# A change to a kernel

A Trainium2 kernel in Tile. Each change is traced through the code before it is run; then its result is given, and at the end why.

## The inputs

From the reference program:

~~~python
kernel_name = 'mk_hybrid_d1_jaxref_r8_3c020f'
~~~

The reference program's inputs, by name, type and shape:

~~~text
L0_attn_a_hidden_states: float32 [4, 512, 128]
L0_attn_a_rms1_w: float32 [128]
L0_attn_a_rms2_w: float32 [128]
L0_attn_a_in_proj_w: float32 [128, 512]
L0_attn_a_conv_w: float32 [256, 1, 4]
L0_attn_a_conv_b: float32 [256]
L0_attn_a_x_proj_w: float32 [256, 96]
L0_attn_a_dt_proj_w: float32 [64, 256]
L0_attn_a_dt_proj_b: float32 [256]
L0_attn_a_A_log: float32 [256, 16]
L0_attn_a_D_skip: float32 [256]
L0_attn_a_out_proj_w: float32 [256, 128]
L0_attn_a_router_w: float32 [128, 8]
L0_attn_a_Wg: float32 [8, 128, 512]
L0_attn_a_Wu: float32 [8, 128, 512]
L0_attn_a_Wd: float32 [8, 512, 128]
L0_attn_b_W_dq: float32 [64, 128]
L0_attn_b_W_uq: float32 [128, 64]
L0_attn_b_W_dkv: float32 [64, 128]
L0_attn_b_W_uk: float32 [128, 64]
L0_attn_b_W_uv: float32 [128, 64]
L0_attn_b_W_o: float32 [128, 128]
L0_ffn_w_gate: int32 [384, 128]
L0_ffn_w_up: int32 [384, 128]
L0_ffn_w_down: int32 [128, 384]
~~~

## The kernel

This version passes the check below. Parts that the changes do not touch are left out, as marked.

~~~python
from contextlib import ExitStack
import concourse.bass as bass
import concourse.tile as tile
from concourse import mybir
from concourse.masks import make_identity
from concourse._compat import with_exitstack
F32 = mybir.dt.float32
I32 = mybir.dt.int32
BF16 = mybir.dt.bfloat16
AF = mybir.ActivationFunctionType
ALU = mybir.AluOpType
AX = mybir.AxisListType
PSUM = bass.MemoryType.PSUM
P = 128
B, L, C = 4, 512, 128
NT = L // P
EI, NS, KW, DTR = 256, 16, 4, 64
NE = EI // P
NEXP, FF = 8, 512
NFC = FF // P
HID = 384
NHC = HID // P
# ... lines 23 to 29 stand in the diff
@with_exitstack
def block_kernel(ctx, tc, x, rms1_w, rms2_w, in_proj_w, conv_w, conv_b, x_proj_w,
                 dt_proj_w, dt_proj_b, A_log, D_skip, out_proj_w, router_w, Wg, Wu, Wd,
                 W_dq, W_dqT, W_uqT, W_dkvT, W_uk, W_uv, W_oT, w_gateT, w_upT, w_downT, out):
    nc = tc.nc
    const = ctx.enter_context(tc.tile_pool(name="const", bufs=1))
    keep = ctx.enter_context(tc.tile_pool(name="keep", bufs=B))
    small = ctx.enter_context(tc.tile_pool(name="small", bufs=4))
    xs = []
    for b in range(B):
        xt = keep.tile([P, NT, C], F32, tag="x", name=f"x{b}")
        nc.sync.dma_start(xt, x[b].rearrange("(t p) c -> p t c", p=P))
        xs.append(xt)
    def load(name, shape, src, eng=None, dt=F32, pool=const):
# ... lines 44 to 50 left out
    cb = load("cb", [P, NE, 1], column(conv_b, NE), nc.scalar)
# ... lines 52 to 54 left out
    A = load("A", [P, NE, NS], A_log.rearrange("(c p) n -> p c n", p=P), nc.scalar)
    Dk = load("Dk", [P, NE, 1], column(D_skip, NE), nc.scalar)
    w_op = load("w_op", [P, NE, C], out_proj_w.rearrange("(c p) m -> p c m", p=P))
    r2w = load("r2w", [P, 1, 1], column(rms2_w, 1))
# ... lines 59 to 62 left out
    w_dq = load("w_dq", [KVL, C], W_dq)
    w_uq = load("w_uq", [KVL, C], W_uqT)
    w_uk = load("w_uk", [P, KVL], W_uk)
    w_uv = load("w_uv", [P, KVL], W_uv)
    w_o = load("w_o", [P, C], W_oT)
    ident = const.tile([P, P], F32, tag="ident", name="ident")
# ... lines 69 to 95 left out
    before = const.tile([P, P], BF16, tag="before", name="before")
# ... lines 97 to 100 left out
    NTG = NT * len(GROUPS[0])
    NTILES = 2 * NTG + NEXP - 1
    ROWS = NTG * P
# ... lines 104 to 116 left out
    fwg = const.tile([P, HID], F32, tag="fwg", name="fwg")
    fwu = const.tile([P, HID], F32, tag="fwu", name="fwu")
# ... lines 119 to 128 left out
        for _ in range(3):
# ... lines 130 to 159 left out
    def transposed(ps, dst, src, scale=None):
        pt = ps.tile([P, L], F32, tag="mm", name="pt")
# ... lines 162 to 173 left out
    place = {b: (g, i) for g, seqs in enumerate(GROUPS) for i, b in enumerate(seqs)}
    dram0 = ctx.enter_context(tc.tile_pool(name="m_dram", bufs=1, space=bass.MemoryType.DRAM))
    sorted_x = [
        dram0.tile([NEXP * ROWS, C], F32, tag=f"xg{g}", name=f"xg{g}") for g in range(len(GROUPS))
    ]
    sorted_y = [
        dram0.tile([NTILES * P, C], F32, tag=f"yg{g}", name=f"yg{g}") for g in range(len(GROUPS))
    ]
    ps = ctx.enter_context(tc.tile_pool(name="ps_m", bufs=1, space=PSUM))
    ps_s = ctx.enter_context(tc.tile_pool(name="ps_s", bufs=2, space=PSUM))
    wt = ctx.enter_context(tc.tile_pool(name="tiles", bufs=2))
    def tmp(name, shape, dt=F32, n=P):
        return wt.tile([n] + shape, dt, tag=name, name=name)
    taken = {}
    def number(b):
        hit = hits[b]
        both = tmp("both", [NT, NEXP], BF16)
        nc.vector.tensor_tensor(both, hit[:, :, 0], hit[:, :, 1], ALU.add)
        pr = ps.tile([P, 2, NT, NEXP], F32, tag="mm", name="prank")
        for i, m in enumerate((before, ones)):
            nc.tensor.matmul(
                pr[:, i].rearrange("p j e -> p (j e)"), m, both.rearrange("p j e -> p (j e)"),
                start=True, stop=True,
            )
        tot = tmp("ctot", [NEXP, NT])
        nc.vector.tensor_copy(tot, pr[:, 1].rearrange("p j e -> p e j"))
        inc = tmp("cinc", [NEXP, NT])
        nc.vector.tensor_tensor_scan(
            inc.rearrange("p e j -> p (e j)"), restart.rearrange("p e j -> p (e j)"),
            tot.rearrange("p e j -> p (e j)"), 0.0, ALU.mult, ALU.add,
        )
        g, at = place[b]
        free = region if at == 0 else taken[g]
        taken[g] = end = tmp("cend", [NEXP])
        nc.vector.tensor_tensor(end, free, inc[:, :, NT - 1], ALU.add)
        nc.vector.tensor_tensor(inc, inc, tot, ALU.subtract)
        nc.vector.tensor_tensor(
            inc, inc, free.unsqueeze(2).to_broadcast([P, NEXP, NT]), ALU.add
        )
        row = tmp("crow", [NT, NEXP])
        nc.vector.tensor_tensor(row, inc.rearrange("p e j -> p j e"), pr[:, 0], ALU.add)
        rows2 = tmp("crows", [NT, 2, NEXP])
        nc.vector.tensor_tensor(
            rows2, hit, row.unsqueeze(2).to_broadcast([P, NT, 2, NEXP]), ALU.mult
        )
        rowf = tmp("crowf", [NT, 2])
        nc.vector.tensor_reduce(rowf, rows2, AX.X, ALU.add)
        nc.vector.tensor_copy(rows[b], rowf)
    def scatter(b):
        g = place[b][0]
        for t in range(NT):
            for k in range(2):
                done = nc.gpsimd.indirect_dma_start(
                    sorted_x[g], bass.IndirectOffsetOnAxis(ap=rows[b][:, t, k : k + 1], axis=0),
                    hs[b][:, t, :], None,
                ).ins
                tc.declare_no_dep(done, group=f"rows{g}", reason="no two tokens have the same row")
                tc.add_to_no_dep_group(f"rows{g}", done)
                yield
    def plan(g):
# ... lines 234 to 244 left out
        for b in GROUPS[g]:
# ... lines 246 to 251 left out
            nc.vector.tensor_reduce(off, by, AX.X, ALU.add)
            nc.vector.tensor_tensor(rows_y[b], off, rows[b], ALU.add)
        ge = tmp("cge", [NTILES, NEXP], F32, 1)
        wide = [1, NTILES, NEXP]
        nc.vector.tensor_tensor(
            ge, tile_f[0:1].unsqueeze(2).to_broadcast(wide),
            ends[0:1].unsqueeze(1).to_broadcast(wide),
            ALU.is_ge,
        )
        of = tmp("cof", [NTILES], F32, 1)
        nc.vector.tensor_reduce(of, ge, AX.X, ALU.add)
        nc.vector.tensor_scalar(of, of, float(NEXP - 1), None, ALU.min)
        nc.vector.tensor_tensor(ge, ge, tiles[0:1].unsqueeze(1).to_broadcast(wide), ALU.mult)
        at = tmp("cat", [NTILES], F32, 1)
        nc.vector.tensor_reduce(at, ge, AX.X, ALU.add)
        nc.vector.tensor_tensor(at, tile_f[0:1], at, ALU.subtract)
        nc.vector.tensor_scalar(at, at, float(P), float(ROWS - P), ALU.mult, ALU.min)
        nc.vector.scalar_tensor_tensor(at, of, float(ROWS), at, ALU.mult, ALU.add)
        both = tmp("cplan", [2, NTILES], I32, 1)
# ... lines 271 to 313 stand in the diff
        for t in range(NT):
            for k in range(2):
                yk = wt.tile([P, C], F32, tag="yk", name="yk", bufs=4)
                nc.gpsimd.indirect_dma_start(
                    yk, None, sorted_y[g],
                    bass.IndirectOffsetOnAxis(ap=rows_y[b][:, t, k : k + 1], axis=0),
                )
                nc.vector.scalar_tensor_tensor(
                    base[b][:, t, :], yk, gates[b][:, t, k : k + 1], base[b][:, t, :],
                    ALU.mult, ALU.add,
                )
                yield
    class Queue:
        def __init__(self):
            self.streams = []
        def add(self, *gens):
            self.streams += gens
        def step(self, n=1):
            while n and self.streams:
                if next(self.streams[0], self) is self:
                    self.streams.pop(0)
                else:
# ... lines 336 to 341 stand in the diff
    with ExitStack() as first:
        w1 = first.enter_context(tc.tile_pool(name="s1", bufs=1))
        w2 = first.enter_context(tc.tile_pool(name="s2", bufs=2))
        w3 = first.enter_context(tc.tile_pool(name="s3", bufs=3))
        dram1 = first.enter_context(tc.tile_pool(name="s_dram", bufs=2, space=bass.MemoryType.DRAM))
        ps_x = first.enter_context(tc.tile_pool(name="ps_x", bufs=1, space=PSUM))
        ps_b = first.enter_context(tc.tile_pool(name="ps_b", bufs=1, space=PSUM))
        ps_y = first.enter_context(tc.tile_pool(name="ps_y", bufs=1, space=PSUM))
        h0, xi, sz, dt, bc, c_d, delta, du = {}, {}, {}, {}, {}, {}, {}, {}
        w_k = w1.tile([P, KW, EI], F32, tag="w_k", name="w_k")
        cwb = w3.tile([P, EI, KW], F32, tag="hst", name="cwb", bufs=2)
        nc.scalar.dma_start(cwb, conv_w.rearrange("e o k -> o e k").to_broadcast([P, EI, KW]))
        for k in range(KW):
            nc.vector.tensor_tensor(w_k[:, k, :], w_in[:, 0:EI], cwb[:, :, k], ALU.mult)
        w_bc = w1.tile([P, NE, 3, 2 * NS], F32, tag="w_bc", name="w_bc")
        nc.vector.tensor_copy(
            w_bc, w_xp[:, :, DTR:].unsqueeze(2).to_broadcast([P, NE, 3, 2 * NS])
        )
        pick32 = w1.tile([96, 2 * NS], F32, tag="pick32", name="pick32")
# ... lines 361 to 363 left out
        pick = w1.tile([96, 2 * NS], BF16, tag="pick", name="pick")
        nc.vector.tensor_copy(pick, pick32)
        hT = w1.tile([P, L + KW - 1], F32, tag="hT", name="hT")
        nc.gpsimd.memset(hT[:, 0 : KW - 1], 0.0)
        decays = []
        for i in range(3):
            da = w1.tile([P, NE, L], F32, tag=f"da{i}", name=f"da{i}")
# ... lines 371 to 393 left out
        integers("sp_y", (w_gateT, w_upT), (fwg, fwu))
        integers("sp_r", (w_downT.rearrange("(c p) m -> p c m", p=P),), (fwd,))
        zero = w3.tile([P, NE * L], F32, tag="hst", name="zero", bufs=2)
        nc.gpsimd.memset(zero, 0.0)
        for xg in sorted_x:
            nc.sync.dma_start(
                xg.rearrange("(p k r) c -> p k (r c)", p=P, k=NEXP * ROWS // P // 8),
                zero.unsqueeze(1).to_broadcast([P, NEXP * ROWS // P // 8, NE * L]),
            )
        def front(b):
            h0[b] = h = w2.tile([P, NT, C], F32, tag="h0", name=f"h0_{b}")
            hn = w1.tile([P, NT, C], F32, tag="hn", name="hn")
            for to, r in ((hn, r01), (h, r0)):
                for t in range(NT):
                    i = b * NT + t
                    nc.vector.tensor_scalar(
                        to[:, t, :], xs[b][:, t, :], mv0[:, b, t, 0:1], r[:, i : i + 1],
                        ALU.subtract, ALU.mult,
                    )
            transposed(ps, hT[:, KW - 1 :], hn, r1w[:, 0, :])
# ... lines 414 to 429 stand in the diff
                nc.scalar.activation(sz[b][:, e, :], pm, AF.Silu)
            yield
            pm = ps.tile([P, L], F32, tag="mm", name="pdt")
            for e in range(NE):
                nc.tensor.matmul(
                    pm[0:DTR, :], w_xp[:, e, 0:DTR], xi[b][:, e, :],
                    start=(e == 0), stop=(e == NE - 1),
                )
            dt[b] = w1.tile([DTR, L], F32, tag="dt", name="dt")
            nc.scalar.copy(dt[b], pm[0:DTR, :])
            pm = ps.tile([P, L], F32, tag="mm", name="pbc")
            for e in range(NE):
                nc.tensor.matmul(
                    pm[0:96, :], w_bc[:, e].rearrange("p g n -> p (g n)"), xi[b][:, e, :],
                    start=(e == 0), stop=(e == NE - 1),
                )
            bc[b] = w2.tile([96, L], BF16, tag="bc", name=f"bc_{b}")
            rest = w1.tile([96, L], F32, tag="bc_rest", name="bc_rest")
            mid = w1.tile([96, L], BF16, tag="bc_mid", name="bc_mid")
# ... lines 449 to 467 stand in the diff
                nc.scalar.activation(y[:, e, :], pd, AF.Abs, bias=dtb[:, e, :])
# ... lines 469 to 526 stand in the diff
                    nc.tensor.matmul(
                        po[:, t, :], y[:, e, t * P : (t + 1) * P], w_op[:, e, :],
                        start=(e == 0), stop=(e == NE - 1),
                    )
            h2 = w2.tile([P, NT, C], F32, tag="h2", name="h2")
# ... lines 532 to 547 stand in the diff
                return a.to_broadcast([P, NT, NEXP])
            lg = tmp("lg")
            nc.vector.tensor_copy(lg, pl)
            best = tmp("best", 1)
            ez = tmp("ez")
            key = tmp("key")
            first = tmp("first", 1)
            sel, hot = (hits[b][:, :, k, :] for k in range(2))
            ranks = rank.unsqueeze(1).to_broadcast([P, NT, NEXP])
            nc.vector.tensor_reduce(best[:, :, 0], lg, AX.X, ALU.max)
            nc.vector.tensor_tensor(ez, lg, wide(best), ALU.subtract)
            nc.scalar.activation(ez, ez, AF.Exp)
            for k, hit in enumerate((sel, hot)):
                if k:
                    nc.vector.tensor_reduce(best[:, :, 0], lg, AX.X, ALU.max)
                nc.vector.tensor_tensor(key, lg, wide(best), ALU.is_equal)
                nc.vector.tensor_tensor(key, key, ranks, ALU.mult)
                nc.vector.tensor_reduce(first[:, :, 0], key, AX.X, ALU.max)
                nc.vector.tensor_tensor(hit, key, wide(first), ALU.is_equal)
                if not k:
                    nc.vector.scalar_tensor_tensor(lg, hit, -BIG, lg, ALU.mult, ALU.add)
            tot = tmp("tot", 1)
            nc.vector.tensor_reduce(tot[:, :, 0], ez, AX.X, ALU.add)
            nc.vector.reciprocal(gates[b][:, :, 0:1], tot)
            nc.vector.tensor_tensor(ez, ez, hot, ALU.mult)
            nc.vector.tensor_reduce(tot[:, :, 0], ez, AX.X, ALU.add)
# ... lines 574 to 596 stand in the diff
            layernorm(xn, src)
            xT = w1.tile([P, L], F32, tag="xT", name="xT")
# ... lines 599 to 614 stand in the diff
                    nc.tensor.matmul(
                        pd[:, t, :], hT[:, f, t * P : (t + 1) * P], fwd[:, f, :],
# ... lines 617 to 642 stand in the diff
            nc.sync.dma_start(
# ... lines 644 to 653 stand in the diff
            nc.vector.tensor_copy(parts[1], rest)
            late.tensor_tensor(parts[2], rest, parts[1], ALU.subtract)
        stores = {}
        def project(b):
            xn = w1.tile([P, NT, C], F32, tag="xn", name="axn")
            layernorm(xn, xs[b])
            yield
            xT = w1.tile([P, L], F32, tag="xT", name="axT")
            transposed(ps, xT, xn)
            pq = ps.tile([P, L], F32, tag="mm", name="pq")
            nc.tensor.matmul(pq, w_qk, xT, start=True, stop=True)
            qk = w2.tile([P, L], F32, tag="qk", name="qk")
            nc.scalar.copy(qk, pq)
            yield
            for rows in (slice(0, KVL), slice(KVL, P)):
                pq = ps.tile([P, L], F32, tag="mm", name="pu")
                nc.tensor.matmul(pq, w_up[rows, :], qk[rows, :], start=True, stop=True)
                parts = w2.tile([P, 3, L], BF16, tag="parts", name="parts")
                rest = w2.tile([P, L], F32, tag="rest", name="rest")
                three([parts[:, i, :] for i in range(3)], pq, rest, nc.scalar.copy, nc.gpsimd)
                if rows.start == 0:
                    q_d = dram.tile([3, HS, NH, L], BF16, tag="q_d", name="q_d")
                    nc.sync.dma_start(q_d.rearrange("j d h l -> (d h) j l"), parts)
                else:
                    k_d = dram.tile([3, 3, HS, NH, L], BF16, tag="k_d", name="k_d")
                    for j in range(3):
                        nc.sync.dma_start(k_d[:, j].rearrange("i d h l -> (d h) i l"), parts)
                yield
            stores[b] = q_d, k_d, qk
        def values(b):
            va, qk = vs[b % 2], stores[b][2]
            pv = ps.tile([P, NT, C], F32, tag="mm", name="pv")
            for t in range(NT):
                nc.tensor.matmul(
                    pv[:, t, :], qk[KVL:P, t * P : (t + 1) * P], veff[KVL:P, :], start=True, stop=True
                )
            nc.vector.tensor_copy(
                va[:, :, 0 : NH * (HS + 1)].rearrange("p t (h r) -> p t h r", h=NH)[:, :, :, 0:HS],
                pv.rearrange("p t (h d) -> p t h d", d=HS),
            )
        def fill(u):
            b, h0 = u // 2, (u % 2) * NU
            q_d, k_d, _ = stores[b]
            for i in range(3):
                at = slice(3 * HS * i, 3 * HS * (i + 1))
                for stack, of in ((qs[u % 3], q_d), (ks[u % 3], k_d[i])):
                    nc.sync.dma_start(
                        stack[at], of[:, :, h0 : h0 + NU, :].rearrange("j d h l -> (j d) h l")
                    )
        def maxima(u):
            q, k = qs[u % 3], ks[u % 3]
            mx = w2.tile([P, NT, NU], F32, tag="mx", name="mx")
            for t in range(NT):
# ... lines 707 to 713 stand in the diff
                            sc[:, c : c + w], q[0:NP9, h, t * P : w], k[0:NP9, h, 0:w],
                            start=(h == h0), stop=False, skip_group_check=True,
                        )
                    nc.tensor.matmul(
                        sc[:, 0 : n * w].rearrange("p (h k) -> p h k", k=w)[:, :, t * P : w],
                        identb, maskq.unsqueeze(1).to_broadcast([P, n, P]),
                        start=False, stop=True, skip_group_check=True,
                    )
                    nc.vector.tensor_reduce(
                        mx[:, t, h0 : h0 + n],
                        sc[:, 0 : n * w].rearrange("p (h k) -> p h k", k=w), AX.X, ALU.max,
                    )
                    yield
            parts = w2.tile([P, NT, 3, NU], BF16, tag="mparts", name="mparts")
            rest = w2.tile([P, NT, NU], F32, tag="mrest", name="mrest")
# ... lines 729 to 735 stand in the diff
                )
            mT = w2.tile([3 * NU, L], BF16, tag="mT", name="mT")
            nc.vector.tensor_copy(mT, pm)
            m_d = dram.tile([3, NU, L], BF16, tag="m_d", name="m_d")
            nc.sync.dma_start(m_d.rearrange("i h l -> (i h) l"), mT)
            nc.sync.dma_start(q[NP9 : NP9 + 3, :, :], m_d)
        scale = float(HS) ** -0.5
        tiles, sums = {}, {}
        yn = {}
        def exps(G):
            u, h0 = G // 2, 4 * (G % 2)
            q, k = qs[u % 3], ks[u % 3]
            tiles[G] = got = [{} for _ in range(4)]
# ... lines 749 to 753 left out
            ):
                pt = ps_t.tile([P, L], F32, tag="st", name="st")
# ... lines 756 to 764 left out
                n, step = len(blocks), blocks[-1][2] // P or 1
# ... lines 766 to 770 left out
                nc.scalar.activation(p, pt, AF.Exp, scale=scale)
                yield
        def weigh(G):
            b, g = divmod(G, NG)
            got = tiles.pop(G)
            po = ps_o.tile([P, L], F32, tag="po", name="po")
            for kt in range(NT):
                for j in range(4):
                    nc.tensor.matmul(
                        po[32 * j : 32 * j + 32, kt * P : L], vs[b % 2][:, kt, (4 * g + j) * (HS + 1) : (4 * g + j) * (HS + 1) + 32],
                        got[j][kt], start=(kt == 0), stop=(kt == NT - 1),
                    )
                yield
            sums[G] = yT = w2.tile([P, L], F32, tag="ayT", name="ayT")
            nc.scalar.copy(yT, po)
            yield
        def divide(G):
            b, g = divmod(G, NG)
# ... lines 789 to 795 stand in the diff
                )
            rec = w2.tile([P, NT, 4, 1], F32, tag="rec", name="rec")
            nc.vector.reciprocal(rec, pt[:, :, :, HS : HS + 1])
            nc.vector.tensor_tensor(
                yn[b][:, :, 4 * g : 4 * g + 4, :],
                rec.to_broadcast([P, NT, 4, HS]), pt[:, :, :, 0:HS], ALU.mult,
            )
            if g == NG - 1:
                nc.gpsimd.tensor_tensor(
                    base[b], xs[b], yn.pop(b).rearrange("p t h d -> p t (h d)"), ALU.add
                )
        def last(b):
            o = w1.tile([P, NT, C], F32, tag="o", name="o")
            yield from ffn(base[b], o)
            nc.sync.dma_start(out[b].rearrange("(t p) c -> p t c", p=P), o)
        def first_ffn(b):
            yield from ffn(base[b], xs[b])
        def run(*gens):
            gens = list(gens)
            while gens:
                for g in list(gens):
                    if next(g, gens) is gens:
                        gens.remove(g)
        def chain(*gens):
            for g in gens:
                yield from g
        def times(n, gen):
            while True:
                for _ in range(n):
                    if next(gen, times) is times:
                        return
                yield
        def steps(queue, n):
            for _ in range(n):
                queue.step()
                yield
        def group(G, more, extra):
            streams = []
            if G < 2 * UNITS:
                streams.append(exps(G))
            if 1 <= G <= 2 * UNITS:
                streams.append(weigh(G - 1))
            step = 0
            while streams:
                for g in list(streams):
                    if next(g, streams) is streams:
                        streams.remove(g)
                for _ in range(1 + step % 2):
                    next(more, None)
                if step % 2 == 1:
                    extra.step()
# ... lines 847 to 867 stand in the diff
                filled += 1
            if u < UNITS and u % 2 == 0:
                values(u // 2)
            more = maxima(u + 1) if u + 1 < UNITS else iter(())
            for G in (2 * u, 2 * u + 1):
                group(G, more, work)
            run(more)
        work.empty()
        run(last(B - 1))
# ... lines 877 to 907 left out
def kernel(**inputs):
# ... lines 909 to 915 left out
    for name, of, flip in _INS:
# ... lines 917 to 919 left out
        args.append(nc.dram_tensor(f"in_{name}_dram", a.shape, _mybir.dt.from_np(a.dtype), kind="ExternalInput").ap())
    args.append(nc.dram_tensor("out_0_dram", (B, L, C), F32, kind="ExternalOutput").ap())
# ... lines 922 to 925 left out
~~~

## The check

Each version is built for the chip and then run in the instruction-level simulator with its race detector on. The run must end, and the outputs must be finite and agree with the reference within bounds. A version can fail by a data race, a semaphore race, a deadlock, NaN or inf, wrong values, a read of memory that it has not written, or a refusal by the build. The simulator fills memory that was never written with NaN and refuses most reads of bytes that still belong to an earlier tile. Tile gives a tile its slot at its first write; tiles of one tag take their slots in the order in which the code first writes them, while other ready work may be reordered; a deadlock over slots is found when the kernel is built. The race detector takes semaphore waits and drains, with what follows from them, as order. Queue order serves between TensorE's matmuls and transposes, except in the row-tile case below; on another engine it does not order a compute instruction's write after an earlier compute instruction's read, whatever the distance. It also counts as data races, when nothing orders them, two engines on one PSUM bank and 32-partition quadrant, reads included; two matmuls from different row tiles of one tiling mode into one bank and quadrant; and two Pool instructions in which different Q7 cores both read or both write the same 16 partitions, the cores being counted from each operand's start partition. A wait on an engine's compute instruction covers its earlier compute instructions. Most reads of SBUF or PSUM bytes last written under another tensor's name are refused, padding included.

## Change 1, to the kernel above

~~~diff
--- before.py
+++ after.py
@@ -23,7 +23,7 @@
 NH, HS, KVL = 16, 8, 64
 NG = 4
 EPS = 1e-5
-WBUFS = 2
+WBUFS = 3
 PBUFS = 12
 GROUPS = [[0, 1], [2, 3]]
 BIG = 3.0e38
@@ -271,43 +271,60 @@
         nc.vector.tensor_copy(both[:, 0], of)
         nc.vector.tensor_copy(both[:, 1], at)
         return both
+    def halved(dst, th, g, other):
+        nc.vector.scalar_tensor_tensor(th, th, 1.0, g, ALU.add, ALU.mult)
+        nc.vector.scalar_tensor_tensor(dst, th, 0.5, other, ALU.mult, ALU.mult)
     def experts(g):
         both = plan(g)
         yield
-        for i in range(NTILES):
-            e = nc.sync.value_load(both[0:1, 0, i : i + 1], min_val=0, max_val=NEXP - 1)
-            at = nc.sync.value_load(both[0:1, 1, i : i + 1], min_val=0, max_val=NEXP * ROWS - P)
-            xt = wt.tile([P, C], F32, tag="xt", name="xt", bufs=3)
-            nc.sync.dma_start(xt, sorted_x[g][bass.ds(at, P), :])
-            wgu = wt.tile([P, 2, FF], F32, tag="wgu", name="wgu", bufs=WBUFS)
-            wd = wt.tile([P, NFC, C], F32, tag="wd", name="wd", bufs=WBUFS)
-            nc.sync.dma_start(wgu[:, 0, :], Wg[bass.ds(e, 1)].rearrange("o p f -> p (o f)"))
-            nc.sync.dma_start(wgu[:, 1, :], Wu[bass.ds(e, 1)].rearrange("o p f -> p (o f)"))
-            nc.sync.dma_start(wd, Wd[bass.ds(e, 1)].rearrange("o (c p) m -> p (o c) m", p=P))
-            pt = ps.tile([P, P], F32, tag="mm", name="mpt")
-            nc.tensor.transpose(pt, xt, ident)
-            xT = wt.tile([P, P], F32, tag="xTm", name="xTm", bufs=3)
-            nc.scalar.activation(xT, pt, AF.Copy, scale=r2w[:, 0, :])
-            pgu = []
-            for k in range(2):
-                pp = ps_s.tile([P, NFC, P], F32, tag="sc", name=("mpg", "mpu")[k])
+        xT, wgu, wd, hidden = {}, {}, {}, {}
+        for i in range(NTILES + 2):
+            if i < NTILES:
+                e = nc.sync.value_load(both[0:1, 0, i : i + 1], min_val=0, max_val=NEXP - 1)
+                at = nc.sync.value_load(
+                    both[0:1, 1, i : i + 1], min_val=0, max_val=NEXP * ROWS - P
+                )
+                xt = wt.tile([P, C], F32, tag="xt", name="xt", bufs=3)
+                nc.sync.dma_start(xt, sorted_x[g][bass.ds(at, P), :])
+                wgu[i] = w = wt.tile([P, 2, FF], F32, tag="wgu", name="wgu", bufs=WBUFS)
+                nc.sync.dma_start(w[:, 0, :], Wg[bass.ds(e, 1)].rearrange("o p f -> p (o f)"))
+                nc.sync.dma_start(w[:, 1, :], Wu[bass.ds(e, 1)].rearrange("o p f -> p (o f)"))
+                wd[i] = wt.tile([P, NFC, C], F32, tag="wd", name="wd", bufs=WBUFS)
+                nc.sync.dma_start(
+                    wd[i], Wd[bass.ds(e, 1)].rearrange("o (c p) m -> p (o c) m", p=P)
+                )
+            if i >= 2:
+                th, pg, pu = hidden.pop(i - 2)
+                hT = wt.tile([P, NFC, P], F32, tag="mh", name="mh")
+                halved(hT, th, pg, pu)
+            if i < NTILES:
+                pt = ps.tile([P, P], F32, tag="mm", name="mpt")
+                nc.tensor.transpose(pt, xt, ident)
+                xT[i] = wt.tile([P, P], F32, tag="xTm", name="xTm", bufs=3)
+                nc.scalar.activation(xT[i], pt, AF.Copy, scale=r2w[:, 0, :])
+            if 1 <= i <= NTILES:
+                x, w = xT.pop(i - 1), wgu.pop(i - 1)
+                pgu = []
+                for k in range(2):
+                    pp = ps_s.tile([P, NFC, P], F32, tag="sc", name=("mpg", "mpu")[k])
+                    for f in range(NFC):
+                        nc.tensor.matmul(
+                            pp[:, f, :], w[:, k, f * P : (f + 1) * P], x, start=True, stop=True
+                        )
+                    pgu.append(pp)
+                th = wt.tile([P, NFC, P], F32, tag="thm", name="thm")
+                nc.scalar.activation(th, pgu[0], AF.Tanh, scale=0.5)
+                hidden[i - 1] = th, *pgu
+            if i >= 2:
+                w = wd.pop(i - 2)
+                pd = ps.tile([P, P], F32, tag="mm", name="mpd")
                 for f in range(NFC):
                     nc.tensor.matmul(
-                        pp[:, f, :], wgu[:, k, f * P : (f + 1) * P], xT, start=True, stop=True
+                        pd, hT[:, f, :], w[:, f, :], start=(f == 0), stop=(f == NFC - 1)
                     )
-                pgu.append(pp)
-            sg = wt.tile([P, NFC, P], F32, tag="sgm", name="sgm")
-            nc.scalar.activation(sg, pgu[0], AF.Silu)
-            hT = wt.tile([P, NFC, P], F32, tag="mh", name="mh")
-            nc.vector.tensor_tensor(hT, sg, pgu[1], ALU.mult)
-            pd = ps.tile([P, P], F32, tag="mm", name="mpd")
-            for f in range(NFC):
-                nc.tensor.matmul(
-                    pd, hT[:, f, :], wd[:, f, :], start=(f == 0), stop=(f == NFC - 1)
-                )
-            y = wt.tile([P, C], F32, tag="ym", name="ym")
-            nc.scalar.copy(y, pd)
-            nc.sync.dma_start(sorted_y[g][i * P : (i + 1) * P, :], y)
+                y = wt.tile([P, C], F32, tag="ym", name="ym")
+                nc.scalar.copy(y, pd)
+                nc.sync.dma_start(sorted_y[g][(i - 2) * P : (i - 1) * P, :], y)
             yield
     def combine(b):
         g = place[b][0]
@@ -336,6 +353,27 @@
                     n -= 1
         def empty(self):
             self.step(1 << 20)
+    w_up = const.tile([P, C], F32, tag="w_up", name="w_up")
+    by_head = w_up.rearrange("p (d h) -> p h d", h=NH)
+    nc.vector.tensor_copy(by_head[0:KVL], w_uq.rearrange("p (h d) -> p h d", d=HS))
+    pk = ps.tile([P, L], F32, tag="mm", name="pk")
+    nc.tensor.matmul(pk[:, 0:C], w_uq, w_dq, start=True, stop=True)
+    m1 = const.tile([P, C], F32, tag="m1", name="m1")
+    nc.vector.tensor_copy(m1, pk[:, 0:C])
+    pk = ps.tile([P, L], F32, tag="mm", name="pk")
+    nc.tensor.matmul(pk[KVL:P, 0:C], w_uk, m1, start=True, stop=True)
+    nc.vector.tensor_copy(
+        by_head[KVL:P], pk[KVL:P, 0:C].rearrange("p (h d) -> p h d", d=HS)
+    )
+    pk = ps.tile([P, L], F32, tag="mm", name="pk")
+    nc.tensor.matmul(pk[KVL:P, 0:C], w_uv, w_o, start=True, stop=True)
+    veff = const.tile([P, C], F32, tag="veff", name="veff")
+    nc.vector.tensor_copy(veff[KVL:P, :], pk[KVL:P, 0:C])
+    vs = []
+    for i in range(2):
+        va = const.tile([P, NT, NH * (HS + 1) + 32], F32, tag=f"va{i}", name=f"va{i}")
+        nc.gpsimd.memset(va, 1.0)
+        vs.append(va)
     nc.scalar.activation(A, A, AF.Exp)
     nc.vector.tensor_scalar(A, A, -1.0, None, ALU.mult)
     work = Queue()
@@ -414,16 +452,22 @@
             yield
             xi[b] = w2.tile([P, NE, L], F32, tag="xi", name=f"xi_{b}")
             sz[b] = w2.tile([P, NE, L], F32, tag="sz", name=f"sz_{b}")
+            pms = []
             for e in range(NE):
-                pm = ps.tile([P, L], F32, tag="mm", name="pm")
+                pm = ps_s.tile([P, L], F32, tag="sc", name="pm")
                 for k in range(KW):
                     nc.tensor.matmul(
                         pm, w_k[:, k, e * P : (e + 1) * P], hT[:, k : k + L],
                         start=(k == 0), stop=(k == KW - 1),
                     )
-                nc.scalar.activation(xi[b][:, e, :], pm, AF.Silu, bias=cb[:, e, :])
+                pms.append(pm)
+                if e == 0:
+                    yield
             for e in range(NE):
-                pm = ps.tile([P, L], F32, tag="mm", name="pm")
+                nc.scalar.activation(xi[b][:, e, :], pms[e], AF.Silu, bias=cb[:, e, :])
+            yield
+            for e in range(NE):
+                pm = ps_s.tile([P, L], F32, tag="sc", name="pm")
                 nc.tensor.matmul(
                     pm, w_in[:, EI + e * P : EI + (e + 1) * P], hT[:, KW - 1 :], start=True, stop=True
                 )
@@ -449,19 +493,19 @@
             cr = w1.tile([2 * NS, L], F32, tag="bc_c", name="bc_c")
             nc.scalar.copy(bc[b], pm[0:96, :])
             nc.scalar.copy(cr, pm[0 : 2 * NS, :])
+            c_d[b] = dram1.tile([NS, L], F32, tag="c_d", name="c_d")
+            nc.sync.dma_start(c_d[b], cr[NS:, :])
+            yield
             nc.vector.tensor_tensor(rest, pm[0:96, :], bc[b], ALU.subtract)
             nc.vector.tensor_copy(mid, rest)
             nc.gpsimd.tensor_copy(bc[b][32:64, :], mid[32:64, :])
             nc.gpsimd.tensor_tensor(bc[b][64:96, :], rest[64:96, :], mid[64:96, :], ALU.subtract)
-            c_d[b] = dram1.tile([NS, L], F32, tag="c_d", name="c_d")
-            nc.sync.dma_start(c_d[b], cr[NS:, :])
-            yield
             y = w1.tile([P, NE, L], F32, tag="sp_y", name="sp_y")
             r = w1.tile([P, NE, L], F32, tag="sp_r", name="sp_r")
             d = w1.tile([P, NE, L], F32, tag="sp_d", name="sp_d")
             delta[b] = dl = w2.tile([P, NE, L], F32, tag="delta", name=f"delta_{b}")
             for e in range(NE):
-                pd = ps.tile([P, L], F32, tag="mm", name="pd")
+                pd = ps_s.tile([P, L], F32, tag="sc", name="pd")
                 nc.tensor.matmul(
                     pd, w_dt[:, e * P : (e + 1) * P], dt[b], start=True, stop=True
                 )
@@ -469,58 +513,75 @@
                 nc.scalar.activation(r[:, e, :], pd, AF.Relu, bias=dtb[:, e, :])
             nc.scalar.activation(y, y, AF.Exp, scale=-1.0)
             nc.scalar.activation(dl, y, AF.Ln, bias=1.0)
+            yield
             nc.vector.tensor_scalar(d, y, 1.0, -1.0, ALU.add, ALU.add)
             nc.gpsimd.tensor_tensor(d, y, d, ALU.subtract)
             nc.vector.tensor_tensor(dl, dl, d, ALU.add)
             nc.vector.tensor_tensor(dl, dl, r, ALU.add)
             du[b] = w2.tile([P, NE, L], F32, tag="du", name=f"du_{b}")
             nc.gpsimd.tensor_tensor(du[b], dl, xi[b], ALU.mult)
-        def scan(b, sides):
-            yp = ps_y.tile([P, NE, L], F32, tag="yp", name="yp")
-            def accumulate(n, hc):
-                for e in range(NE):
-                    nc.tensor.matmul(
-                        yp[:, e, :], ident, hc[:, e, :], start=(n == 0), stop=(n == NS - 1)
-                    )
-            late = []
-            for n in range(NS):
-                pb = ps_b.tile([P, L], F32, tag="pb", name="pb")
+        yps, taps, dec, late = {}, {}, {}, []
+        def decay(s):
+            b, n = divmod(s, NS)
+            dec[s] = da = decays[s % 3]
+            for e in range(NE):
+                nc.scalar.activation(
+                    da[:, e, e:], delta[b][:, e, e:], AF.Exp, scale=A[:, e, n : n + 1]
+                )
+            cs = w3.tile([P, L], F32, tag="cs", name="cs", bufs=4)
+            nc.sync.dma_start(cs, c_d[b][n : n + 1, :].to_broadcast([P, L]))
+            taps[s] = [cs]
+        def spread(s):
+            b, n = divmod(s, NS)
+            pb = ps_b.tile([P, L], F32, tag="pb", name="pb")
+            nc.tensor.matmul(
+                pb, pick[:, n : n + 1].to_broadcast([96, P]), bc[b], start=True, stop=True
+            )
+            taps[s].append(pb)
+        def accumulate(s, hc):
+            b, n = divmod(s, NS)
+            if n == 0:
+                yps[b] = ps_y.tile([P, NE, L], F32, tag="yp", name="yp")
+            for e in range(NE):
                 nc.tensor.matmul(
-                    pb, pick[:, n : n + 1].to_broadcast([96, P]), bc[b], start=True, stop=True
-                )
-                cs = w3.tile([P, L], F32, tag="cs", name="cs", bufs=3)
-                nc.sync.dma_start(cs, c_d[b][n : n + 1, :].to_broadcast([P, L]))
-                da = decays[n % 3]
-                for e in range(NE):
-                    nc.scalar.activation(
-                        da[:, e, e:], delta[b][:, e, e:], AF.Exp, scale=A[:, e, n : n + 1]
-                    )
-                bx = ps_x.tile([P, NE, L], F32, tag="bx", name="bx")
-                nc.vector.tensor_tensor(
-                    bx, du[b], pb.unsqueeze(1).to_broadcast([P, NE, L]), ALU.mult
-                )
-                hst = w3.tile([P, NE, L], F32, tag="hst", name="hst", bufs=2)
-                nc.vector.tensor_tensor_scan(
-                    hst.rearrange("p e l -> p (e l)"), da.rearrange("p e l -> p (e l)"),
-                    bx.rearrange("p e l -> p (e l)"), 0.0, ALU.mult, ALU.add,
-                )
-                hc = w3.tile([P, NE, L], F32, tag="hc", name="hc", bufs=2)
-                nc.gpsimd.tensor_tensor(
-                    hc, hst, cs.unsqueeze(1).to_broadcast([P, NE, L]), ALU.mult
-                )
-                sides(n)
-                late.append((n, hc))
-                if len(late) > 1:
-                    accumulate(*late.pop(0))
-            accumulate(*late.pop(0))
-            return yp
-        def close(b, yp):
-            y = w1.tile([P, NE, L], F32, tag="sp_y", name="y")
+                    yps[b][:, e, :], ident, hc[:, e, :], start=(n == 0), stop=(n == NS - 1)
+                )
+        def scan(s):
+            b = s // NS
+            if s == 0:
+                decay(0)
+                decay(1)
+                spread(0)
+            if s + 2 < B * NS:
+                decay(s + 2)
+            cs, pb = taps.pop(s)
+            bx = ps_x.tile([P, NE, L], F32, tag="bx", name="bx")
+            nc.vector.tensor_tensor(
+                bx, du[b], pb.unsqueeze(1).to_broadcast([P, NE, L]), ALU.mult
+            )
+            hst = w3.tile([P, NE, L], F32, tag="hst", name="hst", bufs=2)
+            nc.vector.tensor_tensor_scan(
+                hst.rearrange("p e l -> p (e l)"), dec.pop(s).rearrange("p e l -> p (e l)"),
+                bx.rearrange("p e l -> p (e l)"), 0.0, ALU.mult, ALU.add,
+            )
+            hc = w3.tile([P, NE, L], F32, tag="hc", name="hc", bufs=2)
+            nc.gpsimd.tensor_tensor(
+                hc, hst, cs.unsqueeze(1).to_broadcast([P, NE, L]), ALU.mult
+            )
+            if s + 1 < B * NS:
+                spread(s + 1)
+            late.append((s, hc))
+            if len(late) > 1:
+                accumulate(*late.pop(0))
+        def close(b):
+            yp = yps.pop(b)
+            y = w1.tile([P, NE, L], F32, tag="y", name="y")
             for e in range(NE):
                 nc.vector.scalar_tensor_tensor(
                     y[:, e, :], xi[b][:, e, :], Dk[:, e, :], yp[:, e, :], ALU.mult, ALU.add
                 )
             nc.gpsimd.tensor_tensor(y, y, sz[b], ALU.mult)
+            yield
             po = ps.tile([P, NT, C], F32, tag="mm", name="po")
             for t in range(NT):
                 for e in range(NE):
@@ -532,16 +593,19 @@
             nc.vector.tensor_tensor(h2, h0[b], po, ALU.add)
             nc.gpsimd.tensor_tensor(base[b], xs[b], h2, ALU.add)
             rmsnorm(hs[b], h2)
+            yield
             hsT = w1.tile([P, L], F32, tag="hsT", name="hsT")
             transposed(ps, hsT, hs[b], r2w[:, 0, :])
-            route(b, hsT)
-            number(b)
-        def route(b, hsT):
             pl = ps.tile([P, NT, NEXP], F32, tag="mm", name="pl")
             for t in range(NT):
                 nc.tensor.matmul(
                     pl[:, t, :], hsT[:, t * P : (t + 1) * P], w_rt, start=True, stop=True
                 )
+            yield
+            route(b, pl)
+            number(b)
+            yield
+        def route(b, pl):
             def tmp(name, n=NEXP):
                 return small.tile([P, NT, n], F32, tag=name, name=name)
             def wide(a):
@@ -574,23 +638,36 @@
             nc.vector.tensor_tensor(gates[b][:, :, 1:2], tot, gates[b][:, :, 0:1], ALU.mult)
         for _ in front(0):
             pass
+        rows_out = Queue()
         for b in range(B):
             ahead = front(b + 1) if b + 1 < B else iter(())
-            def sides(n):
-                if n % 3 == 1:
+            behind = iter(())
+            for n in range(NS):
+                scan(b * NS + n)
+                if n == 0 and b:
+                    behind = close(b - 1)
+                next(behind, None)
+                if n == 4 and b:
+                    rows_out.add(scatter(b - 1))
+                rows_out.step(3)
+                if n >= 2:
                     next(ahead, None)
+                if n == 7 and b and place[b - 1][1] == len(GROUPS[0]) - 1:
+                    g = place[b - 1][0]
+                    work.add(experts(g), *(combine(i) for i in GROUPS[g]))
                 work.step()
-            close(b, scan(b, sides))
-            work.add(scatter(b))
-            g, at = place[b]
-            if at == len(GROUPS[g]) - 1 and b + 1 < B:
-                work.add(experts(g), *(combine(i) for i in GROUPS[g]))
+        accumulate(*late.pop(0))
+        for _ in close(B - 1):
+            work.step(2)
+        rows_out.add(scatter(B - 1))
+        rows_out.empty()
+        work.empty()
     with ExitStack() as fourth:
         w1 = fourth.enter_context(tc.tile_pool(name="a1", bufs=1))
         w2 = fourth.enter_context(tc.tile_pool(name="a2", bufs=2))
         dram = fourth.enter_context(tc.tile_pool(name="a_dram", bufs=2, space=bass.MemoryType.DRAM))
-        ps2 = fourth.enter_context(tc.tile_pool(name="ps_a", bufs=1, space=PSUM))
-        ps_t = fourth.enter_context(tc.tile_pool(name="ps_t", bufs=3, space=PSUM))
+        ps_q = fourth.enter_context(tc.tile_pool(name="ps_q", bufs=2, space=PSUM))
+        ps_t = fourth.enter_context(tc.tile_pool(name="ps_t", bufs=2, space=PSUM))
         ps_o = fourth.enter_context(tc.tile_pool(name="ps_o", bufs=1, space=PSUM))
         def ffn(src, dst):
             xn = w1.tile([P, NT, C], F32, tag="xn", name="xn")
@@ -599,16 +676,18 @@
             transposed(ps, xT, xn)
             yield
             hT = w1.tile([P, NHC, L], F32, tag="fh", name="fh")
-            for f in range(NHC):
-                cols = slice(f * P, (f + 1) * P)
-                pg = ps_s.tile([P, L], F32, tag="sc", name="pg")
-                nc.tensor.matmul(pg, fwg[:, cols], xT, start=True, stop=True)
-                pu = ps_s.tile([P, L], F32, tag="sc", name="pu")
-                nc.tensor.matmul(pu, fwu[:, cols], xT, start=True, stop=True)
-                sg = w2.tile([P, L], F32, tag="sg", name="sg")
-                nc.scalar.activation(sg, pg, AF.Silu)
-                nc.vector.tensor_tensor(hT[:, f, :], sg, pu, ALU.mult)
-            yield
+            for f in range(NHC + 1):
+                if f:
+                    halved(hT[:, f - 1, :], th, pg, pu)
+                if f < NHC:
+                    cols = slice(f * P, (f + 1) * P)
+                    pg = ps_s.tile([P, L], F32, tag="sc", name="pg")
+                    nc.tensor.matmul(pg, fwg[:, cols], xT, start=True, stop=True)
+                    pu = ps_s.tile([P, L], F32, tag="sc", name="pu")
+                    nc.tensor.matmul(pu, fwu[:, cols], xT, start=True, stop=True)
+                    th = w2.tile([P, L], F32, tag="th", name="th")
+                    nc.scalar.activation(th, pg, AF.Tanh, scale=0.5)
+                    yield
             pd = ps.tile([P, NT, C], F32, tag="mm", name="fpd")
             for t in range(NT):
                 for f in range(NHC):
@@ -617,26 +696,10 @@
                         start=(f == 0), stop=(f == NHC - 1),
                     )
             nc.vector.tensor_tensor(dst, src, pd, ALU.add)
-        w_up = w1.tile([P, C], F32, tag="w_up", name="w_up")
-        by_head = w_up.rearrange("p (d h) -> p h d", h=NH)
-        nc.vector.tensor_copy(by_head[0:KVL], w_uq.rearrange("p (h d) -> p h d", d=HS))
-        pk = ps.tile([P, L], F32, tag="mm", name="pk")
-        nc.tensor.matmul(pk[:, 0:C], w_uq, w_dq, start=True, stop=True)
-        m1 = w1.tile([P, C], F32, tag="m1", name="m1")
-        nc.vector.tensor_copy(m1, pk[:, 0:C])
-        pk = ps.tile([P, L], F32, tag="mm", name="pk")
-        nc.tensor.matmul(pk[KVL:P, 0:C], w_uk, m1, start=True, stop=True)
-        nc.vector.tensor_copy(
-            by_head[KVL:P], pk[KVL:P, 0:C].rearrange("p (h d) -> p h d", d=HS)
-        )
-        pk = ps.tile([P, L], F32, tag="mm", name="pk")
-        nc.tensor.matmul(pk[KVL:P, 0:C], w_uv, w_o, start=True, stop=True)
-        veff = w1.tile([P, C], F32, tag="veff", name="veff")
-        nc.vector.tensor_copy(veff[KVL:P, :], pk[KVL:P, 0:C])
         NP9 = 9 * HS
         NU = NH // 2
         UNITS = 2 * B
-        qs, ks, vs = [], [], []
+        qs, ks = [], []
         for i in range(3):
             qs.append(w1.tile([96, NU, L], BF16, tag=f"qs{i}", name=f"qs{i}"))
             k = w1.tile([96, NU, L], BF16, tag=f"ks{i}", name=f"ks{i}")
@@ -644,10 +707,6 @@
                 k[NP9 : NP9 + 3, :, :], below.unsqueeze(1).to_broadcast([3, NU, L])
             )
             ks.append(k)
-        for i in range(2):
-            va = w1.tile([P, NT, NH * (HS + 1) + 32], F32, tag=f"va{i}", name=f"va{i}")
-            nc.gpsimd.memset(va, 1.0)
-            vs.append(va)
         def three(parts, x, rest, early, late):
             early(parts[0], x)
             nc.vector.tensor_tensor(rest, x, parts[0], ALU.subtract)
@@ -707,7 +766,7 @@
                 w = (t + 1) * P
                 n = L // w
                 for h0 in range(0, NU, n):
-                    sc = ps_s.tile([P, L], F32, tag="sc", name="sc")
+                    sc = ps_q.tile([P, L], F32, tag="sq", name="sc")
                     for h in range(h0, h0 + n):
                         c = (h - h0) * w
                         nc.tensor.matmul(
@@ -729,7 +788,7 @@
             three(
                 [parts[:, :, i, :] for i in range(3)], mx, rest, nc.vector.tensor_copy, nc.vector
             )
-            pm = ps2.tile([3 * NU, L], BF16, tag="mm2", name="pmx")
+            pm = ps.tile([3 * NU, L], BF16, tag="mm", name="pmx")
             for t in range(NT):
                 nc.tensor.transpose(
                     pm[:, t * P : (t + 1) * P], parts[:, t].rearrange("p i h -> p (i h)"), identb
@@ -789,7 +848,7 @@
             yT = sums.pop(G)
             if g == 0:
                 yn[b] = w2.tile([P, NT, NH, HS], F32, tag="yn", name="yn")
-            pt = ps2.tile([P, NT, 4, 32], F32, tag="mm2", name="pyt")
+            pt = ps.tile([P, NT, 4, 32], F32, tag="mm", name="pyt")
             for t in range(NT):
                 nc.tensor.transpose(
                     pt[:, t].rearrange("p h r -> p (h r)"), yT[:, t * P : (t + 1) * P], ident
@@ -847,21 +906,16 @@
                 step += 1
             if 2 <= G <= 2 * UNITS + 1:
                 divide(G - 2)
+        work.add(first_ffn(0), project(0))
         work.empty()
-        run(first_ffn(0))
-        work.add(experts(1), combine(2))
-        run(project(0), steps(work, 3))
         fill(0)
         fill(1)
-        run(times(3, maxima(0)), chain(first_ffn(1), project(1)), steps(work, 4))
-        begin = {
-            2: lambda: (first_ffn(2), project(2), combine(3)), 3: lambda: (first_ffn(3), last(0)),
-            4: lambda: (project(3),), 5: lambda: (last(1),), 7: lambda: (last(2),),
-        }
+        work.add(first_ffn(1), project(1), experts(1), combine(2), first_ffn(2), project(2))
+        work.add(combine(3), first_ffn(3))
+        run(times(3, maxima(0)), steps(work, 12))
+        begin = {3: lambda: (project(3), last(0)), 5: lambda: (last(1),), 7: lambda: (last(2),)}
         filled = 2
         for u in range(UNITS + 1):
-            if u in (2, 3):
-                work.empty()
             work.add(*begin.get(u, tuple)())
             while filled < min(u + 3, UNITS) and filled // 2 in stores:
                 fill(filled)
~~~

### Trace

1. Hunks in order.
- `WBUFS` 2 to 3: one more slot for `wgu` (4 KiB per partition) and `wd` (2 KiB).
- `experts` becomes a three-stage pipeline. `halved` replaces Silu, and the `sc` tiles `pg`, `pu` are held across a `yield`.
- `w_up`, `m1`, `veff`, `va0`, `va1` move to `const`, ahead of the first stack.
- `front`: `pm` and `pd` move to `ps_s` tag `sc`, with new yields. `pbc` (tag `mm`) is held across a yield.
- `scan` is split into `decay`, `spread`, `accumulate`. `cs` gets bufs 4, `y` gets its own tag, `close` becomes a generator and holds `pl` across a yield.
- New main loop with `rows_out`, `behind`, `ahead`, `work`.
- Fourth stack: `ps2` removed, `ps_q` added (2 banks), `ps_t` 3 to 2, `ffn` holds `pg`, `pu` across a yield.
- `pmx` and `pyt` move to `ps` tag `mm`; new work order.

2. PSUM banks. First stack: `mm` 1, `sc` 2, `bx` 2, `pb` 1, `yp` 2, total 8. Fourth stack: 1+2+2+2+1 = 8. Both fit the 8 banks.

3. SBUF. First stack growth per partition: weights 6 KiB; `thm` replaces `sgm`; `w_up`, `m1`, `veff` 1.5 KiB; `va` 2 × 4×176×4 = 5632 bytes; `cs` 2 KiB; `y` 4 KiB. About 19 KiB. The total cannot be formed, since several `const` and `keep` allocations are left out.

4. `halved`. (tanh(g/2)+1)·g·0.5 = g·sigmoid(g), so the value equals Silu times `other`. Each `scalar_tensor_tensor` takes one PSUM tensor (`g`, then `other`), within the one-input limit in the Trainium skill, "PSUM — Partial Sum Buffer". `th` is written by the Tanh before it is read.

5. `front` segments. next1: normalise and transpose. next2: `pm` e=0 written, held. next3: `pm` e=1, both Silu reads. next4: `sz`. next5: `pdt`, `pbc` written, held. next6: `rest` reads `pbc`, two `pd` tiles each read at once. next7: `du[b]`. With `n >= 2` these fall at n=2..8. So one `sc` slot is held from n=3 to n=4, and the `mm` slot from n=6 to n=7.

6. Is `delta[b+1]` ready for the look-ahead? `decay(s + 2)` first reaches b+1 at n=14, and `spread(s + 1)` at n=15; `front` ended at n=8. `close(b-1)` reads `xi`, `sz`, `h0` at n=0 and n=1, before `front(b+1)` takes the second-slot reuse at n=2 and later. `yp` of b-1: `scan(16b)` runs `accumulate(16b-1)`, `close` reads `yp` at n=0, and the new `yp` is allocated in `scan(16b+1)`. The order holds.

7. `pl` is held from n=2 (`behind` step 3) to n=3. Also at n=2, `next(ahead)` runs `transposed(ps, hT...)`, which allocates `pt` on tag `mm` with one slot. Does this close a cycle? `pt` needs `pl` released. The only reader is `nc.vector.tensor_copy(lg, pl)`, written at n=3. That copy depends on the `pl` matmuls and a `lg` slot, and on nothing that follows from `pt`. Tile may reorder ready work, so the copy can be scheduled before the transposes into `pt`. First writes on `mm` keep code order `pl`, `pt`, `prank`. No cycle here.

8. `work` in the first stack. `experts(0)` is added at b=2, n=7 (`place[1][1] == 1`). `scatter(1)` was added at n=4 and its 8 items drain in steps of 3 at n=4, 5, 6, so all rows are written before any `xt` load. `number(1)` ran at n=3, so `taken[0]` exists for `plan`. Steps: n=7 `plan`, n=8 i=0, n=15 i=7. NTILES = 2·8+8−1 = 23, so i runs to 24. At b=3: n=0 is i=8, n=15 is i=23. `plan` at n=7 comes after next6, which reads `pbc`. At b=3 `ahead` is empty, so `front` never allocates `sc` while `experts` holds both slots: `front(3)` last uses `sc` at b=2, n=7, and `experts` first at n=9 (i=1).

9. `experts` slots. Trip i: `halved` reads the pair from i−2, written on trip i−1, before the new pair is allocated. Two `sc` slots suffice. `wd[i]` lives from trip i to i+2, three live tiles, `WBUFS = 3`. `wgu` needs two. The last trip i=24 writes rows 22·128 to 23·128, inside `NTILES * P`.

10. b=3, n=2: `close(2)` holds `pl`, then `work.step()` runs i=10, allocating `mpt` and `mpd` on `mm`. As in step 7 the reader of `pl` does not depend on them. The PSUM tiles held elsewhere (`pb`, `yp` and the `sc` pair of `experts`) are not needed by that copy either. At the end `close(3)` holds `pl` only while `combine` steps run, which use no PSUM. `work.empty()` finishes `combine(0)`, `combine(1)` before `first_ffn(0)` reads `base[0]`.

11. Fourth stack order. `Queue.step` runs streams one after another, so `ffn` and `experts(1)`, both holding two `sc` slots over a yield, never interleave. `maxima` has left `sc` for `sq`. `mm` tiles in `ffn`, `project`, `divide`, `values` and `maxima` are written and read within one segment.

12. Does `stores` fill in time? Steps: `first_ffn` about 5, `project` 4, `experts` 26, `combine` 8. The queue holds 5+4+26+8+5+4 = 52 steps up to `project(2)`, then 8+5 for `combine(3)` and `first_ffn(3)`, then `project(3)` 4, cumulative 69. Twelve are spent first. `group` steps `extra` on odd steps; `weigh` has 5 yields, and the `exps` count depends on lines left out (749 to 770). `values(2)` at u=4 needs `stores[2]`: 40 steps over 8 groups, 5 per group. `values(3)` at u=6 needs 57 steps over 12 groups. `maxima(u + 1)` for unit 4 runs during u=3 and needs `fill(4)` at the start of u=3: 40 steps in 6 groups, about 7 per group. If `stores` lacks 2 then, the `while` skips the fill and `maxima(4)` reads `qs[1]`, which still holds unit 1, giving wrong maxima.

13. Count of `exps` yields. Causal blocks per head cover 512+384+256+128 = 1280 columns, four heads 5120, each `st` tile holds 512, so 10 yields. Ten passes with a yield plus one exhausting pass give steps 0..10, with odd steps 1, 3, 5, 7, 9: five `extra` steps per group. The 10 is derived from shapes, as the loop header is not printed. By the start of u=3: 12+30 = 42 steps. `stores[2]` is set only on the call after the last yield of `project(2)`, step 53, reached in u=4. Recount of `ffn`: yields after transpose and three in the loop, so 4; totals become 4+4+26+8+4+4 = 50, set on step 51. Start of u=4: 52 steps, so `values(2)` succeeds. At the start of u=3, `2 in stores` is false, `fill(4)` is skipped, and `maxima(4)` runs on unit 1's q and k.

14. Consequence. At u=4 `fill(4)` writes rows 0..71 correctly, while rows 72..74 hold the maxima of batch 0, other heads. Softmax is shift-invariant, so a wrong shift cancels in `divide` unless exp overflows or underflows. `stores[3]`: 50+8+4+4 = 66, set on step 67; start of u=5 has 62, so `maxima(6)` is also stale, and u=6 has 72. Scores are scaled by 8^-0.5; overflow needs a scaled gap of about 88. The three-part bf16 splits suggest care for precision, with integer-valued weights only in the FFN. Input magnitudes are left out. `last(0)` joins at u=3 and runs after step 66, once `base[0]` is final from `divide(3)` at u=2.

15. Weighing. No deadlock or race was found. The stale maxima of steps 13 and 14 are certain if `exps` yields 10 times. A kernel that computes exact maxima in a separate pass implies wide scores, so a mismatched shift is forecast to overflow exp or zero a row sum, giving inf or NaN. A pass remains possible with small scores, and SBUF space is the other open risk.

Verdict before the run: it produces NaN or inf (chance of passing: 40 in 100).

### Result

The version produced NaN or inf.

~~~text
NonfiniteError: dt.float32@st_6349_set:[[512, 128], [1, 512]]_acted has 2321 nonfinite elements, 3.54156494140625%
~~~

## Trying a fix

Steps 13 and 14 found it: without `stores[2]`, `fill(4)` slips past `maxima(4)`. The message's 2321 nonfinite elements, 3.54% of a 128 by 512 activated `st` tile, fit the overflow of `AF.Exp` under that stale shift. `maxima(6)` has the same late fill.

~~~diff
--- before.py
+++ after.py
@@ -918,4 +918,6 @@
         for u in range(UNITS + 1):
             work.add(*begin.get(u, tuple)())
+            while u + 1 < UNITS and (u + 1) // 2 not in stores:
+                work.step()
             while filled < min(u + 3, UNITS) and filled // 2 in stores:
                 fill(filled)
~~~

At u=3 the new loop spends about nine steps and sets `stores[2]`, so `fill(4)` precedes `maxima(4)`. At u=5 about 71 steps are spent against the 67 that `stores[3]` needs, and the loop guards that too. The queue always holds the missing `project`, so the loop ends. No tile or byte is added, and the streams keep their order. A race or wrong value later in the run, hidden by the early stop, remains the risk. Chance of passing: 85 in 100.

The patched version passed the check.

The pass confirms that filling before `maxima` closes the fault; the patched version was not run on a chip. It cures the order at any yield count. The figures "about nine" and "about 71", and the late fill of `maxima(6)`, rest on ten `exps` yields, a guess at left-out lines. It gives up some interleaving in the code: steps missing at u=3 are written together before that unit's groups. The guard covers unit 6 too, and by that count takes no step there.

## Why change 1 failed

The rule comes from the code: `maxima(u + 1)` runs whenever `u + 1 < UNITS`, while its `fill` is skipped unless `filled // 2 in stores`; Tile orders the accesses that the program traces and cannot add a missing load. The kernel before the change ran `if u in (2, 3): work.empty()`, which finished `project(2)` before the fill at u=3. The order is fixed in the traced program, so a chip would use the same wrong maxima (not run).

The trace in hindsight. Steps 13 and 14 decided it. Step 12 was false: "`first_ffn` about 5" is 4, "52 steps" is 50, "cumulative 69" is 66, "40 steps" is 39 and "57 steps" is 55. Steps 13 and 14 corrected the totals. Step 13's first figure, "step 53, reached in u=4", was also false: it is step 51, reached during u=3, after that unit's fill was skipped. The ten `exps` yields rested on left-out lines; five or six steps per group both give the stale read, and fewer would leave `values(2)` without `stores[2]`. The score range in steps 14 and 15 was a guess. The runs settle that SBUF fits, that no slot deadlock arises, and that the first failure reported was in Exp, not a zero row sum. The patched version passed the whole check, so no second fault that the patch does not cure was hidden behind the first in this run.

To carry over. When a change reorders generator work or removes a `work.empty()`, count the yields up to the line that sets each readiness flag, and check that a load skipped by a guard such as `in stores` also holds back the code that reads the buffer. A softmax shift taken from other data cancels only while Exp neither overflows nor underflows.
